# A change to a kernel

A Trainium2 kernel in raw Bass. Each change is traced through the code before it is run; then its result is given, and at the end why.

## The inputs

From the reference program:

~~~python
kernel_name = 'mk_seq_preln_d2_jaxref_r8_1d0784'
~~~

The reference program's inputs, by name, type and shape:

~~~text
L0_attn_x: float32 [2, 1024, 128]
L0_attn_Wq: float32 [128, 128]
L0_attn_Wk: float32 [128, 128]
L0_attn_Wv: float32 [128, 128]
L0_attn_Wo: float32 [128, 128]
L0_attn_W_gamma: float32 [16]
L0_attn_b_gamma: float32 [16]
L0_attn_W_lambda: float32 [16]
L0_attn_b_lambda: float32 [16]
L0_ffn_router_w: float32 [16, 128]
L0_ffn_bias: float32 [16]
L0_ffn_gate_w: float32 [16, 128, 128]
L0_ffn_up_w: float32 [16, 128, 128]
L0_ffn_down_w: float32 [16, 128, 128]
L0_ffn_sh_gate_w: float32 [128, 256]
L0_ffn_sh_up_w: float32 [128, 256]
L0_ffn_sh_down_w: float32 [256, 128]
L1_attn_A: float32 [128, 128]
L1_attn_B: float32 [128, 128]
L1_attn_C: float32 [128, 128]
L1_attn_gamma: float32 [128]
L1_attn_beta: float32 [128]
L1_ffn_q_w: float32 [128, 128]
L1_ffn_q_b: float32 [128]
L1_ffn_k_w: float32 [128, 64]
L1_ffn_k_b: float32 [64]
L1_ffn_v_w: float32 [128, 64]
L1_ffn_v_b: float32 [64]
L1_ffn_o_w: float32 [128, 128]
L1_ffn_o_b: float32 [128]
L1_ffn_router_w: float32 [128, 8]
L1_ffn_router_b: float32 [8]
L1_ffn_w1: float32 [8, 128, 256]
L1_ffn_b1: float32 [8, 256]
L1_ffn_w2: float32 [8, 256, 128]
L1_ffn_b2: float32 [8, 128]
~~~

## The kernel

This version passes the check below. Parts that the changes do not touch are left out, as marked.

~~~python
from contextlib import ExitStack
import concourse.bass as bass
from concourse import mybir
F32 = mybir.dt.float32
I32 = mybir.dt.int32
F16 = mybir.dt.float16
BF16 = mybir.dt.bfloat16
ALU = mybir.AluOpType
ACT = mybir.ActivationFunctionType
AX = mybir.AxisListType.X
B, T, D = 2, 1024, 128
P = 128
NT = B * T // P
TB = T // P
CH = 512
NC = B * T // CH
H1, DK = 16, 8
E0, NG, TKG, K0, NSH = 16, 4, 2, 4, 2
WR = 4
SEG = 256
SEGS = T // SEG
# ... lines 22 to 27 left out
ZSCALE = 64.0
# ... lines 29 to 31 left out
    def __init__(self, eng, sem, base=0):
        self.eng, self.sem, self.base, self.n = eng, sem, base, 0
# ... lines 34 to 52 left out
def moments_step(nc, k, stats, small):
    mean, rstd, dif, cv = (small[:, q, :] for q in range(4))
    if k == 0:
        nc.vector.tensor_tensor(dif, stats[:, :, 1], stats[:, :, 4], ALU.subtract)
# ... lines 57 to 69 left out
def layer_norm(nc, link, dst, src, stats, small, done, n=NT):
# ... lines 71 to 74 left out
    for i in range(n):
        nc.vector.tensor_scalar(dst[:, i, :], src[:, i, :], small[:, 0, i:i + 1], small[:, 1, i:i + 1],
                                ALU.subtract, ALU.mult).then_inc(done, 1)
def seg_tiles(c):
    n = SEG // P
    return [b * TB + c * n + q for b in range(B) for q in range(n)]
def build(nc, a, out):
    ctx = ExitStack()
    with ctx:
        def sb(name, shape, dt=F32):
            return ctx.enter_context(nc.sbuf_tensor(name, shape, dt))
        def sem(name):
            return ctx.enter_context(nc.semaphore(name))
        banks = ctx.enter_context(nc.psum_tensor("banks", [P, 8, 512], F32))
        ps = [banks[:, i, :] for i in range(8)]
        m = {
            "x": sb("x", [P, NT, D]), "xn": sb("xn", [P, NT, D]), "xT": sb("xT", [P, B * T]),
# ... lines 92 to 102 left out
        with ExitStack() as both:
            m["wt"] = both.enter_context(nc.sbuf_tensor("wt", [P, WR, 3, D], F32))
            m["comb"] = both.enter_context(nc.sbuf_tensor("comb", [P, NT, E0], F32))
# ... lines 106 to 112 left out
    def sb(name, shape, dt=F32):
        return own.enter_context(nc.sbuf_tensor(name, shape, dt))
    def sem(name):
        return own.enter_context(nc.semaphore(name))
    return sb, sem
def gated_recurrence(nc, own, a, m, g, ps):
    sb, sem = scoped(nc, own)
# ... lines 120 to 123 left out
    par = sb("par", [P, 4, H1])
    qT = sb("qT", [P, B * T])
    vT = sb("vT", [P, B * T])
    rhoE = sb("rhoE", [P, B * T])
    uT = sb("uT", [P, B * T])
# ... lines 129 to 133 left out
    w = sb("w", [P, 2, T])
    S = sb("S", [P, 2, T])
    qS = sb("qS", [P, 2, T])
    ld_w, ld_p, ld_o = sem("a_ld_w"), sem("a_ld_p"), sem("a_ld_o")
# ... lines 138 to 146 left out
    with nc.Block() as block:
        @block.sync
        def _(sp):
# ... lines 150 to 152 left out
            for k, name in enumerate(("W_gamma", "b_gamma", "W_lambda", "b_lambda")):
                src = a[name].rearrange("(o h) -> o h", o=1)
                sp.dma_start(par[:, k, :], src.broadcast_to([P, H1])).then_inc(ld_p, 16)
        @block.scalar
        def _(act):
            act.dma_start(ident[:], a["ident"]).then_inc(g["ld_id"], 16)
            for k, name in enumerate(("WkT", "WqT", "WvT")):
                act.dma_start(wT[:, (1, 0, 2)[k], :], a[name]).then_inc(ld_w, 16)
# ... lines 161 to 175 left out
            nc.scalar.activation(gat[:, 0:2].rearrange("p k i h -> p (k i h)"),
                                 gat[:, 0:2].rearrange("p k i h -> p (k i h)"), ACT.Tanh, scale=0.5).then_inc(th_done, 1)
# ... lines 178 to 183 left out
        def _(pool):
            pool.wait_ge(ld_w, 48)
# ... lines 186 to 188 left out
            for b in range(B):
                for j in range(DK):
# ... lines 191 to 196 left out
                    nc.gpsimd.tensor_tensor(qS[:, n % 2, :], S[:, n % 2, :], qT[:, T * b:T * b + T],
                                            ALU.mult).then_inc(qS_done, 1)
        @block.tensor
        def _(pe):
# ... lines 201 to 204 left out
            pe.wait_ge(ld_w, 48)
# ... lines 206 to 218 left out
            def key_column(n):
                if n >= 2:
                    pe.wait_ge(w_done, n - 1)
                for h in range(2):
                    c = T * (n // DK) + CH * h
# ... lines 224 to 244 left out
            for n in range(B * DK):
# ... lines 246 to 249 left out
                for i in range(TB):
                    mm = nc.tensor.matmul(ps[4 + 2 * b + i // 4][:, P * (i % 4):P * (i % 4) + P],
                                          qS[:, n % 2, P * i:P * i + P], wo_rep[:, j, :],
                                          start=(j == 0 and i % 4 == 0), stop=(j == DK - 1), skip_group_check=True)
                mm.then_inc(o_ps, 1)
        @block.vector
        def _(ve):
# ... lines 257 to 275 left out
            bc = lambda k: par[:, k, :].rearrange("p (o h) -> p o h", o=1).broadcast_to([P, NT, H1])
# ... lines 277 to 302 left out
            for n in range(B * DK):
                b = n // DK
                ve.wait_ge(k_ps, n + 1)
                for h in range(2):
                    ins = nc.vector.tensor_tensor(w[:, n % 2, CH * h:CH * h + CH],
                                                  uT[:, T * b + CH * h:T * b + CH * h + CH],
# ... lines 309 to 313 left out
                nc.vector.tensor_tensor_scan(S[:, n % 2, :], rhoE[:, T * b:T * b + T], w[:, n % 2, :], 0.0,
# ... lines 315 to 318 left out
def turn_tiles(nc, eng, ps, src, ident, ready, turned, first=0):
# ... lines 320 to 322 left out
def grouped_experts(nc, own, a, m, ps):
    sb, sem = scoped(nc, own)
# ... lines 325 to 327 left out
    rw = sb("b_rw", [P, E0])
    bias = sb("b_bias", [P, E0])
    sc = sb("b_sc", [P, NT, E0])
    s = sb("b_s", [P, NT, E0])
    gs = sb("b_gs", [P, 6, NT, NG])
    rank = sb("b_rank", [P, NT, E0 * E0])
    rk = sb("b_rk", [P, NT, E0])
# ... lines 335 to 337 left out
    ld_c, ld_s, ld_w = sem("b_ld_c"), sem("b_ld_s"), [sem(f"b_ld_w{j}") for j in range(WR)]
    dve, xn_done, xT_ps, xT_done = sem("b_dve"), sem("b_xn"), sem("b_xT_ps"), sem("b_xT")
    logit, esig = sem("b_logit"), sem("b_esig")
    h_ps, u_ps, th_done, hu_done, y_ps, acc_done = (sem("b_" + n) for n in ("h", "u", "th", "hu", "y", "acc"))
    gtmp = sem("b_gtmp")
    SHARED = NSH * NC
    first = xT[:].rearrange("p (b t) -> p b t", b=B)[:, :, 0:SEG]
    with nc.Block() as block:
        @block.sync
        def _(sp):
            sp.dma_start(rw[:], a["router0"]).then_inc(ld_c, 16)
            sp.dma_start(bias[:], a["bias0"].rearrange("(o e) -> o e", o=1).broadcast_to([P, E0])).then_inc(ld_c, 16)
            for k in range(NSH):
                sp.dma_start(wsh[:, k].rearrange("p m c -> p (m c)"), a["moe0"][E0 + k]).then_inc(ld_s, 16)
            w = a["moe0"][0:E0].rearrange("(f k) r c -> k f r c", k=WR)
            for j in range(WR):
                sp.dma_start(wt[:, j].rearrange("p m c -> p (m c)"), w[j, 0]).then_inc(ld_w[j], 16)
            with nc.sync.Fori(1, E0 // WR) as f:
                for j in range(WR):
                    sp.wait_ge(y_ps, f * WR + (SHARED - WR + j + 1))
                    sp.dma_start(wt[:, j].rearrange("p m c -> p (m c)"),
                                 w[j, bass.ds(f, 1)].rearrange("o r c -> r (o c)")).then_inc(ld_w[j], 16)
        @block.scalar
        def _(act):
# ... lines 362 to 365 left out
            nc.scalar.activation(sc[:].rearrange("p i e -> p (i e)"), ps[4][:, 0:NT * E0], ACT.Exp,
                                 scale=-1.0).then_inc(esig, 1)
            nc.scalar.preload_act_table(ACT.Tanh)
            def half_tanh(n, k):
                act.wait_ge(h_ps, n + 1)
                act.wait_ge(hu_done, n + 1)
                nc.scalar.activation(th[:, k, :], ps[k][:], ACT.Tanh, scale=0.5).then_inc(th_done, 1)
            with nc.scalar.Fori(0, (SHARED + E0) // 2) as f:
# ... lines 374 to 376 left out
        def _(pe):
# ... lines 378 to 380 left out
            for i in range(NT):
                mm = nc.tensor.matmul(ps[4][:, E0 * i:E0 * i + E0], xT[:, P * i:P * i + P], rw[:], start=True, stop=True)
# ... lines 383 to 388 left out
            def down(n, k, w):
# ... lines 390 to 394 left out
                mm.then_inc(y_ps, 1)
# ... lines 396 to 401 left out
            pe.wait_ge(ld_w[0], 16)
            up(SHARED, 0, wt[:, 0], first)
            down(SHARED - 1, 1, wsh[:, NSH - 1])
            with nc.tensor.Fori(0, E0 // WR - 1) as f:
                for j in range(WR):
                    nxt = (j + 1) % WR
                    pe.wait_ge(ld_w[nxt], f * 16 + (16 if j + 1 < WR else 32))
                    up(f * WR + (SHARED + j + 1), (j + 1) % 2, wt[:, nxt], first)
                    down(f * WR + (SHARED + j), j % 2, wt[:, j])
            for j in range(WR):
                n = SHARED + E0 - WR + j
                if j + 1 < WR:
                    pe.wait_ge(ld_w[j + 1], 16 * (E0 // WR))
# ... lines 415 to 417 left out
        def _(ve):
# ... lines 419 to 425 left out
            link(nc.vector.reciprocal(flat(sc[:]), flat(sc[:])))
            link(nc.vector.tensor_tensor(s[:], sc[:], bias[:].rearrange("p (o e) -> p o e", o=1).broadcast_to([P, NT, E0]),
                                         ALU.add))
            mem = [flat(s[:]).rearrange("p (i g q) -> p i g q", i=NT, g=NG)[:, :, :, q] for q in range(4)]
            nc.vector.tensor_tensor(gs[:, 0], mem[0], mem[1], ALU.add)
            nc.vector.tensor_tensor(gs[:, 1], mem[2], mem[3], ALU.add)
            nc.vector.tensor_tensor(gs[:, 2], mem[0], mem[1], ALU.max)
            link(nc.vector.tensor_tensor(gs[:, 3], mem[2], mem[3], ALU.max))
            nc.vector.tensor_tensor(gs[:, 0], gs[:, 0], gs[:, 1], ALU.max)
            link(nc.vector.tensor_tensor(gs[:, 4], gs[:, 2], gs[:, 3], ALU.add))
            link(nc.vector.tensor_tensor(gs[:, 0], gs[:, 0], gs[:, 4], ALU.max))
            ranks(nc, link, gs[:, 5], gs[:, 0], rank, NG)
            keep = gs[:, 4]
            link(nc.vector.tensor_scalar(flat(keep), flat(gs[:, 5]), float(TKG), None, ALU.is_lt))
            keep_e = keep.rearrange("p i (g o) -> p (i g) o", o=1).broadcast_to([P, NT * NG, E0 // NG])
            s_g = flat(s[:]).rearrange("p (ig q) -> p ig q", q=E0 // NG)
            link(nc.vector.tensor_tensor(s_g, s_g, keep_e, ALU.mult))
            link(nc.vector.tensor_scalar(flat(keep), flat(keep), 1.0, None, ALU.subtract))
            link(nc.vector.tensor_tensor(s_g, s_g, keep_e, ALU.add))
            ranks(nc, link, rk[:], s[:], rank, E0)
            link(nc.vector.tensor_scalar(flat(rk[:]), flat(rk[:]), float(K0), None, ALU.is_lt))
            link(nc.vector.tensor_tensor(sc[:], sc[:], rk[:], ALU.mult))
            link(nc.vector.tensor_reduce(tot[:], sc[:], AX, ALU.add))
            link(nc.vector.tensor_scalar(tot[:], tot[:], 1e-20, None, ALU.add))
            link(nc.vector.reciprocal(tot[:], tot[:]))
            link(nc.vector.tensor_scalar(tot[:], tot[:], 1.25, None, ALU.mult))
            link(nc.vector.tensor_tensor(comb[:], sc[:], tot[:].rearrange("p (i o) -> p i o", o=1).broadcast_to([P, NT, E0]),
                                         ALU.mult))
            def silu(n, k):
                ve.wait_ge(th_done, n + 1)
                nc.vector.scalar_tensor_tensor(out=act_[:, k, :], in0=th[:, k, :], scalar=1.0, in1=ps[k][:],
                                               op0=ALU.add, op1=ALU.mult).then_inc(gtmp, 1)
                ve.wait_ge(u_ps, n + 1)
                ve.wait_ge(gtmp, n + 1)
                nc.vector.tensor_tensor(act_[:, k, :], act_[:, k, :], ps[2 + k][:], ALU.mult).then_inc(hu_done, 1)
            def accumulate(n, k, tiles, weight):
                ve.wait_ge(y_ps, n + 1)
                ve.wait_ge(acc_done, n + 2)
                for q, i in enumerate(tiles):
                    ins = nc.vector.scalar_tensor_tensor(out=x[:, i, :], in0=ps[4 + k][:, P * q:P * q + P],
                                                         scalar=weight(i), in1=x[:, i, :], op0=ALU.mult, op1=ALU.add)
                ins.then_inc(acc_done, 1)
            def shared(n):
                accumulate(n, n % 2, range(4 * (n % NC), 4 * (n % NC) + 4), lambda i: 0.5)
            def expert(n, k, e):
                accumulate(n, k, seg_tiles(0), lambda i: comb[:, i, bass.ds(e, 1)])
            silu(0, 0)
            for n in range(1, SHARED):
                silu(n, n % 2)
                shared(n - 1)
            silu(SHARED, 0)
            shared(SHARED - 1)
            with nc.vector.Fori(0, E0 // 2 - 1) as f:
                for k in range(2):
                    silu(f * 2 + (SHARED + 1 + k), 1 - k)
                    expert(f * 2 + (SHARED + k), k, f * 2 + k)
            silu(SHARED + E0 - 1, 1)
            expert(SHARED + E0 - 2, 0, E0 - 2)
            expert(SHARED + E0 - 1, 1, E0 - 1)
def ranks(nc, link, out, val, beats, n):
    beats = beats[:, :, 0:n * n].rearrange("p t (i j) -> p t i j", j=n)
    for j in range(n):
        for lo, hi, op in ((0, j + 1, ALU.is_gt), (j + 1, n, ALU.is_ge)):
            if lo == n:
                continue
            ins = nc.vector.tensor_tensor(beats[:, :, lo:hi, j], val[:, :, j:j + 1].broadcast_to([P, NT, hi - lo]),
                                          val[:, :, lo:hi], op)
    link(ins)
    link(nc.vector.tensor_reduce(out, beats, AX, ALU.add))
def gelu_recurrence(nc, own, a, m, ps):
    sb, sem = scoped(nc, own)
    x, xn, xT, stats, small, ident = (m[k] for k in ("x", "xn", "xT", "stats", "small", "ident"))
    wt, comb = m["wt"], m["comb"]
    HALF = 32
    RING = 2 * HALF
    SLOT = RING // WR
    ROUNDS = SEG // RING
    GATE, TANH, UP, GATED, HIDDEN, DOWN, ADD = 0, 2, 4, 3, 7, 10, 12
    wABC = sb("c_w", [P, 3, D])
    A12 = sb("c_A12", [P, 2, D], F16)
# ... lines 506 to 513 stand in the diff
    nx = sb("c_nx", [P, 4, D])
    nxT = sb("c_nxT", [P, B, SEG + RING])
    stats4 = sb("c_stats4", [P, 4, 6])
    small4 = sb("c_small4", [P, 4, 4])
    th = sb("c_th", [P, 4, P])
    hid = sb("c_hid", [P, 4, P])
    hT = sb("c_hT", [P, 4, P])
    yn = sb("c_yn", [P, 4, D])
    xs = sb("c_xs", [P, 4, D])
    hT_in, fy_ps, fm, yn_done, fp, xs_in, fn_done = (sem("c_f_" + n) for n in ("hT", "y", "m", "yn", "p", "xs", "n"))
    ld_a, ld_w = sem("c_lda"), [sem(f"c_ld_w{j}") for j in range(WR)]
    dve, nx_done, nxT_ps, nxT_done, xc_in = (sem("c_" + n) for n in ("dve", "nx", "nxT_ps", "nxT", "xc"))
    zero, split, h1_done, hf_done, h2_done, z_ps, kept = (sem("c_" + n) for n in
# ... lines 527 to 547 stand in the diff
        @block.sync
        def _(sp):
            for k, name in enumerate(("AT", "BT", "CT")):
                sp.dma_start(wABC[:, k, :], a[name]).then_inc(ld_a, 16)
            for k, name in enumerate(("gamma", "beta")):
                sp.dma_start(gb[:, k, :], a[name].rearrange("(o e) -> o e", o=1).broadcast_to([P, D])).then_inc(ld_a, 16)
            att = m["att"]
            for dst, name in (("wqk", "wqk"), ("wv", "wv1"), ("wo", "wo1"), ("idb", "identb")):
                sp.dma_start(att[dst][:], a[name]).then_inc(att["ld_c"], 16)
            for k, name in enumerate(("bqk", "ob1", "rows")):
                sp.dma_start(att["col"][:, k:k + 1], a[name].rearrange("(p o) -> p o", o=1)).then_inc(att["ld_c"], 16)
# ... lines 559 to 570 stand in the diff
            def begin(c):
                act.wait_ge(nxT_ps, c + 1)
                nc.scalar.copy(nxT[:, :, 0:SEG], ps[0][:].rearrange("p (b t) -> p b t", b=B)).then_inc(nxT_done, 1)
            def turn(c, r, beside):
                steps = c * SEG + r * RING
# ... lines 576 to 586 stand in the diff
                        nc.scalar.activation(th[:, 2 * q:2 * q + 2, :].rearrange("p i c -> p (i c)"), ps[q][:, 0:2 * P],
                                             ACT.Tanh, scale=0.5).then_inc(th_done, 2)
# ... lines 589 to 637 stand in the diff
                if GATE <= w < GATE + 4 or UP <= w < UP + 4:
                    up = w >= UP
                    i = w % 4
                    if w == GATE:
                        pe.wait_ge(ld_w[j], c * (16 * (E0 // WR)) + r * 16 + 16)
                    if w in (GATE, GATE + 2):
                        pe.wait_ge(added, before + (2 + i))
                    t = c * SEG + ((i // 2) * T + SEG + P * (i % 2))
                    nc.tensor.matmul(ps[2 * up + i // 2][:, P * (i % 2):P * (i % 2) + P], wt[:, j, int(up), :],
                                     xT[:, bass.ds(t, P)], start=True, stop=True).then_inc(up_ps if up else gate_ps, 1)
                elif DOWN <= w < DOWN + 4:
                    i = w - DOWN
                    pe.wait_ge(hid_done, before + (2 * (i // 2) + 2))
                    nc.tensor.matmul(ps[i // 2][:, P * (i % 2):P * (i % 2) + P], hid[:, i, :], wt[:, j, 2, :],
                                     start=True, stop=True).then_inc(down_ps, 1)
            def begin(c):
                for i in range(4):
                    pe.wait_ge(nx_done, c * 4 + (i + 1))
                    mm = nc.tensor.transpose(ps[0][:, P * i:P * i + P], nx[:, i, :], ident[:])
                mm.then_inc(nxT_ps, 1)
                pe.wait_ge(nxT_done, c + 1)
                for par in range(2):
                    inputs(0, par, par)
            def turn(c, r, beside):
                steps = c * SEG + r * RING
# ... lines 663 to 672 stand in the diff
                    if beside == "experts":
                        beside_step(s, c, r, tiles)
                    if beside == "finished" and F_PRODUCT <= s < F_PRODUCT + 4:
                        i = s - F_PRODUCT
                        pe.wait_ge(hT_in, r + 1)
                        nc.tensor.matmul(ps[0][:, P * i:P * i + P], hT[:, i, :], wABC[:, 2, :],
                                         start=True, stop=True).then_inc(fy_ps, 1)
                    if s in (SLOT - 2, SLOT - 1):
                        inputs(1, s % 2, r * RING + (HALF + s % 2))
# ... lines 682 to 688 stand in the diff
            mm.then_inc(y_ps, 1)
        @block.vector
        def _(ve):
# ... lines 692 to 699 stand in the diff
                for i in range(4):
                    ins = nc.vector.bn_stats(stats4[:, i, :], tiles[i])
                link(ins)
                ln_moments(nc, link, stats4, small4)
                for i in range(4):
                    nc.vector.tensor_scalar(nx[:, i, :], tiles[i], small4[:, 0, i:i + 1], small4[:, 1, i:i + 1],
                                            ALU.subtract, ALU.mult).then_inc(nx_done, 1)
                assert link.n == NORM
            norm(0, Chain(ve, dve), [x[:, i, :] for i in seg_tiles(0)])
            link = Chain(ve, dve, NORM)
            ve.wait_ge(ld_a, 80)
            link(nc.vector.tensor_scalar(wABC[:, 0:2], wABC[:, 0:2], ZSCALE, None, ALU.mult))
            link(nc.vector.tensor_copy(A12[:, 0, :], wABC[:, 0, :]))
            link(nc.vector.tensor_copy(A1f[:], A12[:, 0, :]))
            nc.vector.tensor_tensor(A12[:, 1, :], wABC[:, 0, :], A1f[:], ALU.subtract).then_inc(split, 1)
            LINKS = NORM + link.n
            def beside_step(s, c, r, tiles):
                j, w = s // SLOT, s % SLOT
                before = tiles + 4 * j
                if GATED <= w < GATED + 4:
                    i = w - GATED
                    ve.wait_ge(th_done, before + (2 * (i // 2) + 2))
                    nc.vector.scalar_tensor_tensor(out=hid[:, i, :], in0=th[:, i, :], scalar=1.0,
                                                   in1=ps[i // 2][:, P * (i % 2):P * (i % 2) + P],
                                                   op0=ALU.add, op1=ALU.mult).then_inc(gated, 1)
                elif HIDDEN <= w < HIDDEN + 4:
                    i = w - HIDDEN
                    ve.wait_ge(up_ps, before + (2 * (i // 2) + 2))
                    ve.wait_ge(gated, before + (i + 1))
                    nc.vector.tensor_tensor(hid[:, i, :], hid[:, i, :], ps[2 + i // 2][:, P * (i % 2):P * (i % 2) + P],
                                            ALU.mult).then_inc(hid_done, 1)
                elif ADD <= w < ADD + 4:
                    i = w - ADD
                    if s == ADD:
                        ve.wait_ge(xc_in, c * 3 + 2)
                    ve.wait_ge(down_ps, before + (2 * (i // 2) + 2 + 4 * WR))
                    nc.vector.scalar_tensor_tensor(out=xc[:, i, :], in0=ps[i // 2][:, P * (i % 2):P * (i % 2) + P],
                                                   scalar=cc[:, i, bass.ds(r * WR + j, 1)], in1=xc[:, i, :],
                                                   op0=ALU.mult, op1=ALU.add).then_inc(added, 1)
            def finished_step(s, r):
                before = r * (2 * (MOMENTS + 1))
                for k, (stats_at, norm_at) in enumerate(((F_STATS, F_NORM), (F_STATS2, F_NORM2))):
                    src = lambda i: xs[:, i, :] if k else ps[0][:, P * i:P * i + P]
                    done = before + k * (MOMENTS + 1)
                    if s == stats_at:
                        if k:
                            ve.wait_ge(xs_in, r + 1)
                        else:
                            ve.wait_ge(fy_ps, r * 4 + 4)
                    if stats_at <= s < stats_at + 4:
                        ins = nc.vector.bn_stats(stats4[:, s - stats_at, :], src(s - stats_at))
                        if s == stats_at + 3:
                            ins.then_inc(fm, 1)
                    elif stats_at + 4 <= s < norm_at:
                        step = s - stats_at - 4
                        ve.wait_ge(fm, done + (step + 1))
                        moments_step(nc, step, stats4, small4).then_inc(fm, 1)
                    elif norm_at <= s < norm_at + 4:
                        i = s - norm_at
                        if i == 0:
                            ve.wait_ge(fm, done + (MOMENTS + 1))
                        nc.vector.tensor_scalar((nx if k else yn)[:, i, :], src(i), small4[:, 0, i:i + 1], small4[:, 1, i:i + 1],
                                                ALU.subtract, ALU.mult).then_inc(fn_done if k else yn_done, 1)
            def turn(c, r, beside):
                steps = c * SEG + r * RING
# ... lines 765 to 771 stand in the diff
                        finished_step(s, r)
            def end(c):
                ve.wait_ge(added, c * (4 * E0) + (4 * E0 + 4))
                norm(c + 1, Chain(ve, dve, c * NORM + LINKS), [xc[:, i, :] for i in range(4)])
            chunks(nc.vector, lambda c: None, turn, end)
            link = Chain(ve, dve, LINKS + (SEGS - 1) * NORM)
            tiles = [ps[1][:, P * i:P * i + P] for i in range(4)]
            ve.wait_ge(y_ps, 1)
            for i in range(4):
                ins = nc.vector.bn_stats(stats4[:, i, :], tiles[i])
            link(ins)
            ln_moments(nc, link, stats4, small4)
            ve.wait_ge(xs_in, ROUNDS - 1)
            for i in range(4):
                ins = nc.vector.tensor_scalar(yn[:, i, :], tiles[i], small4[:, 0, i:i + 1], small4[:, 1, i:i + 1],
                                              ALU.subtract, ALU.mult)
            link(ins)
            whole = lambda k: gb[:, k, :].rearrange("p (o e) -> p o e", o=1).broadcast_to([P, 4, D])
            link(nc.vector.tensor_tensor(yn[:], yn[:], whole(0), ALU.mult))
            link(nc.vector.tensor_tensor(yn[:], yn[:], whole(1), ALU.add))
            last = xv[:, SEGS - 1]
            link(nc.vector.tensor_tensor(last, last, pairs(yn), ALU.add))
def attention_experts(nc, own, a, m, ps, out):
    sb, sem = scoped(nc, own)
    e = {
        "mla": sb("d_mla", [P, B * T]),
        "wt": sb("e_wt", [P, 2, 4, D]),
        "b1": sb("e_b1", [P, 2 * E1]),
        "b2": sb("e_b2", [E1, D]),
        "rw": sb("e_rw", [P, E1]),
        "rb": sb("e_rb", [P, E1]),
        "ld_c": sem("e_ld_c"), "ld_w": [sem("e_ld_w0"), sem("e_ld_w1")],
    }
    with ExitStack() as inner:
        attention(nc, inner, a, m, ps, e)
    gelu_experts(nc, own, a, m, ps, e, out)
PARTS = 3
TERMS = ((0, 0), (0, 1), (1, 0), (1, 1), (0, 2), (2, 0))
MAX_ROW = len(TERMS) * KPH
GROUPS = B * NHG
HALVES = 2 * GROUPS
UNITS = 16
ALL_UNITS = HALVES * UNITS
LAG = 20
PV_LAG = 3
NE = 16
EXP_BANKS = 3
NM = 2 * PARTS
ATT_LOADS = 16 * 9
TURN_AT = 6
T_END = ALL_UNITS + LAG + TURN_AT
def selections():
    import numpy as np
    sel = np.zeros((2, H3, KPH, NHG, 2, PARTS, HG, 32), np.float32)
    for h in range(H3):
        for t, parts in enumerate(TERMS):
            for side in range(2):
                for k in range(KPH):
                    sel[side, h, k, h // HG, side, parts[side], h % HG, t * KPH + k] = 1
    return sel.reshape(P, NHG * 2 * PARTS * P)
SPREADS = [(n, side, h) for n in range(GROUPS) for side in (1, 0) for h in range(2)]
def half_of(unit):
    g, u = unit // UNITS, unit % UNITS
    return g, g // 2, g % 2, u
def pair_uses():
    maxima, turns, n = {}, {}, 0
    for t in range(T_END):
        if t < ALL_UNITS:
            maxima[t] = n
            n += 1
        g = (t - LAG - UNITS - TURN_AT) / UNITS
        if g >= 0 and g == int(g):
            turns[int(g)] = n
            n += 1
    turns[HALVES - 1] = n
    return maxima, turns
def slot_uses():
    spreads, rows, exps, n = {}, {}, {}, 0
    for i in range(4):
        spreads[i] = n
# ... lines 852 to 869 left out
def attention(nc, own, a, m, ps, e):
    sb, sem = scoped(nc, own)
    x, xn, xT, stats, small, ident = (m[k] for k in ("x", "xn", "xT", "stats", "small", "ident"))
    banks, mla = m["banks"], e["mla"]
    wqk, wv, wo, col, vb, sel, idb = (m["att"][k] for k in ("wqk", "wv", "wo", "col", "vb", "sel", "idb"))
    ld_c = m["att"]["ld_c"]
    NORMED = seg_tiles(SEGS - 1)
    CHUNKS = (0, 2, 1, 3)
    assert not [i for i in NORMED if i // 4 in CHUNKS[:2]]
    qk = sb("d_qk", [P, B * T])
    part = sb("d_part", [P, PARTS, B * T], BF16)
    vall = sb("d_vall", [P, GROUPS, TB, HG, KPH])
    vs = sb("d_vs", [P, 2, TB, HG, 32])
    rows = sb("d_rows", [P, 2, GROUPS, T], BF16)
# ... lines 884 to 893 left out
    qk_ps, qk_done, split, v_ps, v_done, hs_in = (sem("d_" + n) for n in ("qk_ps", "qk", "split", "v_ps", "v", "hs"))
# ... lines 895 to 904 left out
    with nc.Block() as block:
        @block.sync
        def _(sp):
            w = a["moe1"].rearrange("(f k) r c -> k f r c", k=2)
            for k in range(2):
                sp.dma_start(e["wt"][:, k].rearrange("p m c -> p (m c)"), w[k, 0]).then_inc(e["ld_w"][k], 16)
# ... lines 911 to 914 left out
        def _(act):
# ... lines 916 to 943 left out
            def exponent(op):
# ... lines 945 to 947 left out
                nc.scalar.activation(ex[:, op % NE, :], slot(EXPS[op])[:], ACT.Exp, scale=0.5).then_inc(slot_out, 1)
# ... lines 949 to 974 left out
        def _(pool):
            nc.gpsimd.memset(vs[:], 1.0).then_inc(vs_done, 1)
            nc.gpsimd.memset(mrow[:].rearrange("p k s h c -> p (k s h c)"), 0.0).then_inc(ready, 1)
            for c in range(NC // B, NC):
                pool.wait_ge(qk_done, CHUNKS.index(c) + 1)
                at = slice(CH * c, CH * c + CH)
                for k in range(PARTS):
                    nc.gpsimd.tensor_copy(part[:, k, at], qk[:, at]).then_inc(split_b, 1)
                    if k < PARTS - 1:
                        pool.wait_ge(split_b, PARTS * (c - NC // B) + k + 1)
                        nc.gpsimd.tensor_tensor(qk[:, at], qk[:, at], part[:, k, at], ALU.subtract).then_inc(rest_b, 1)
                        pool.wait_ge(rest_b, (PARTS - 1) * (c - NC // B) + k + 1)
            pool.wait_ge(xn_done, len(NORMED))
            lastv = lambda t: t[:].rearrange("p (b c q) d -> p c b q d", b=B, q=SEG // P)[:, SEGS - 1]
# ... lines 989 to 993 left out
            def maxima_to_rows(g):
# ... lines 995 to 1000 left out
                for p in range(PARTS):
                    pool.wait_ge(mrow_done, NM * g + 2 * p + 1)
                    nc.gpsimd.tensor_copy(part_of(p), top).then_inc(mrow_done, 1)
                    if p < PARTS - 1:
                        pool.wait_ge(mrow_done, NM * g + 2 * p + 2)
                        nc.gpsimd.tensor_tensor(top, top, part_of(p), ALU.subtract).then_inc(mrow_done, 1)
# ... lines 1007 to 1014 left out
        def _(pe):
# ... lines 1016 to 1043 left out
            def spread(i):
                n, side, h = SPREADS[i]
                c = (n // NHG) * T + CH * h
# ... lines 1047 to 1049 left out
                for k in range(PARTS):
                    if i < 4:
                        pe.wait_ge(split, PARTS * (c // CH) + k + 1)
# ... lines 1053 to 1055 left out
            def scores(unit):
# ... lines 1057 to 1062 left out
                at = CH * qh + P * tile
                for j in range(2):
                    r = 32 * (2 * heads + j)
                    mm = nc.tensor.matmul(ps[pair(use) + j][:], rows[r:r + 32, 0, n, at:at + P],
# ... lines 1067 to 1069 left out
            def q_and_max(g):
# ... lines 1071 to 1073 left out
                nc.tensor.matmul(out[:], idb[:], rows[:, 0, g // 2, CH * (g % 2):CH * (g % 2) + CH],
                                 start=True, stop=False, skip_group_check=True)
                for i in range(4):
                    mm = nc.tensor.matmul(out[:, P * i:P * i + P], mrow[:, g % 2, i].rearrange("p h c -> p (h c)"), idb[:],
                                          start=False, stop=True, skip_group_check=True)
                mm.then_inc(slot_ps, 1)
            def weights(unit):
                g, n, qh, u = half_of(unit)
                at = P * (u // 2)
                if u == 0:
                    pe.wait_ge(slot_out, QROWS[g] + 1)
                for j in range(2):
# ... lines 1086 to 1088 left out
                    nc.tensor.matmul(slot(use)[:], rows[r:r + 32, 1, n, at:at + P], qm[r:r + 32, g % 2, :],
                                     start=True, stop=True, tile_position=(r, 0)).then_inc(slot_ps, 1)
            def values(k):
# ... lines 1092 to 1098 left out
                for piece in range(2):
                    c = 256 * piece
                    for hh in range(HG):
                        mm = nc.tensor.matmul(ps[7][32 * hh:32 * hh + 32, c:c + 256], vs[:, n % 2, tt, hh, :],
                                              ex[:, (HG * k + hh) % NE, c:c + 256], start=(tt == 0 and piece == 0),
                                              stop=(tt == TB - 1), tile_position=(0, 32 * hh), skip_group_check=True)
# ... lines 1105 to 1139 left out
        def _(ve):
# ... lines 1141 to 1145 left out
            for q, i in enumerate(NORMED):
                nc.vector.tensor_scalar(xn[:, i, :], x[:, i, :], small[:, 0, q:q + 1], small[:, 1, q:q + 1],
                                        ALU.subtract, ALU.mult).then_inc(xn_done, 1)
            for c in range(NC // B):
                ve.wait_ge(qk_done, CHUNKS.index(c) + 1)
                at = slice(CH * c, CH * c + CH)
                for k in range(PARTS):
                    nc.vector.tensor_copy(part[:, k, at], qk[:, at]).then_inc(split, 1)
                    if k < PARTS - 1:
                        ve.wait_ge(split, PARTS * c + k + 1)
                        link(nc.vector.tensor_tensor(qk[:, at], qk[:, at], part[:, k, at], ALU.subtract))
# ... lines 1157 to 1197 left out
def gelu_experts(nc, own, a, m, ps, e, out):
    sb, sem = scoped(nc, own)
    x, ident = m["x"], m["ident"]
    mla, wt, b1, b2, rw, rb = (e[k] for k in ("mla", "wt", "b1", "b2", "rw", "rb"))
    ld_c, ld_w = e["ld_c"], e["ld_w"]
# ... lines 1203 to 1207 left out
    combT = sb("e_combT", [E1, B * T])
# ... lines 1209 to 1211 left out
    cT_ps, cT_done, b_ps, b_in, h_ps, act_done, y_ps, acc_done = (
        sem("e_" + n) for n in ("cT_ps", "cT", "b_ps", "b_in", "h", "act", "y", "acc"))
    with nc.Block() as block:
        @block.sync
        def _(sp):
            w = a["moe1"].rearrange("(f k) r c -> k f r c", k=2)
            with nc.sync.Fori(1, E1 // 2) as f:
                for k in range(2):
                    sp.wait_ge(y_ps, f * (2 * NC) + ((k - 1) * NC + 2))
                    sp.dma_start(wt[:, k].rearrange("p m c -> p (m c)"),
                                 w[k, bass.ds(f, 1)].rearrange("o r c -> r (o c)")).then_inc(ld_w[k], 16)
# ... lines 1223 to 1228 left out
        def _(act):
# ... lines 1230 to 1232 left out
            nc.scalar.preload_act_table(ACT.Gelu)
# ... lines 1234 to 1236 left out
            def expert(n, k, turned=None):
                nc.scalar.copy(b1e[:, k], b1[:, bass.ds(n * 2, 2)]).then_inc(b_cur, 1)
                act.wait_ge(b_cur, n + 1)
                for c in range(NC):
                    act.wait_ge(y_ps, n * NC + (c + 1))
                    for h in range(2):
                        act.wait_ge(h_ps, n * (2 * NC) + (2 * c + h + 1))
                        nc.scalar.activation(act_[:, c % 2, h, :], ps[2 * (c % 2) + h][:], ACT.Gelu,
# ... lines 1245 to 1247 left out
            with nc.scalar.Fori(0, E1 // 2 - 1) as f:
# ... lines 1249 to 1253 left out
        def _(pe):
# ... lines 1255 to 1264 left out
            def down(n, k, c):
# ... lines 1266 to 1271 left out
                mm.then_inc(y_ps, 1)
# ... lines 1273 to 1278 left out
            def b2_product(c):
# ... lines 1280 to 1282 left out
                for i in range(4):
                    at = CH * c + P * i
                    mm = nc.tensor.matmul(ps[6 + c % 2][:, P * i:P * i + P], combT[:, at:at + P], b2[:], start=True, stop=True)
                mm.then_inc(b_ps, 1)
            def expert(n, k, after, beside=None):
                down(n, k, 0)
                for c in range(1, NC + 1):
                    if c + 1 < NC:
                        up(n, k, c + 1)
                    elif after is not None:
                        if c + 1 == NC:
                            pe.wait_ge(ld_w[1 - k], after)
# ... lines 1295 to 1299 left out
            pe.wait_ge(ld_w[0], 16)
            up(FIRST, 0, 0)
            up(FIRST, 0, 1)
            with nc.tensor.Fori(0, E1 // 2 - 1) as f:
# ... lines 1304 to 1309 left out
        def _(ve):
            link = Chain(ve, dve)
            flat = lambda t: t.rearrange("p i e -> p (i e)")
            nc.vector.memset(rk[:], 0.0).then_inc(y_ps, 2)
# ... lines 1314 to 1320 left out
            nc.vector.tensor_tensor(pr[:], pr[:], wide(tot[:], E1), ALU.subtract).then_inc(arg, 1)
# ... lines 1322 to 1334 left out
            def expert(n, last=False):
                for c in range(NC):
                    ve.wait_ge(y_ps, n * NC + (c + 3))
                    for i in range(4 * c, 4 * c + 4):
                        ins = nc.vector.scalar_tensor_tensor(out=x[:, i, :], in0=ps[4 + c % 2][:, P * (i % 4):P * (i % 4) + P],
                                                             scalar=pr[:, i, bass.ds(n, 1)], in1=x[:, i, :],
# ... lines 1341 to 1347 left out
            with nc.vector.Fori(0, E1 - 1) as n:
                expert(n)
            expert(E1 - 1, last=True)
def kernel(**inputs):
# ... lines 1352 to 1356 left out
    arrays = {
        "x": i["L0_attn_x"],
        "WqT": i["L0_attn_Wq"].T, "WkT": i["L0_attn_Wk"].T, "WvT": i["L0_attn_Wv"].T, "WoT": i["L0_attn_Wo"].T,
# ... lines 1360 to 1362 left out
        "AT": i["L1_attn_A"].T, "BT": i["L1_attn_B"].T, "CT": i["L1_attn_C"].T,
# ... lines 1364 to 1370 left out
        "b1T": i["L1_ffn_b1"].reshape(16, 128).T, "b2": i["L1_ffn_b2"],
        "router1": i["L1_ffn_router_w"], "rb1": i["L1_ffn_router_b"],
        "router0": i["L0_ffn_router_w"].T, "bias0": i["L0_ffn_bias"],
# ... lines 1374 to 1386 left out
~~~

## The check

Each version is built for the chip and then run in the instruction-level simulator with its race detector on. The run must end, and the outputs must be finite and agree with the reference within bounds. A version can fail by a data race, a semaphore race, a deadlock, NaN or inf, wrong values, a read of memory that it has not written, or a refusal by the build. The simulator fills memory that was never written with NaN and refuses most reads of bytes that still belong to an earlier tile.

## Change 1, to the kernel above

~~~diff
--- before.py
+++ after.py
@@ -506,8 +506,8 @@
     A1f = sb("c_A1f", [P, D])
     gb = sb("c_gb", [P, 2, D])
     h1 = sb("c_h1", [P, RING, B], F16)
+    hq = sb("c_hq", [P, RING, B], F16)
     h2 = sb("c_h2", [P, RING, B], F16)
-    hf = sb("c_hf", [P, RING, B])
     hall = sb("c_hall", [P, B, T])
     xc = sb("c_xc", [P, 4, D])
     cc = sb("c_cc", [P, 4, E0])
@@ -527,21 +527,25 @@
                                                          ("zero", "split", "h1", "hf", "h2", "z", "kept"))
     gate_ps, up_ps, down_ps, th_done, gated, hid_done, added = (sem("c_" + n) for n in
                                                                ("gate", "up", "down", "th", "gated", "hid", "added"))
-    y_ps = sem("c_y")
+    y_ps, guess_ps, hq_done = sem("c_y"), sem("c_guess"), sem("c_hq")
     xv = x[:].rearrange("p (b c q) d -> p c b q d", b=B, q=SEG // P)
     xnv = xn[:].rearrange("p (b c q) d -> p c b q d", b=B, q=SEG // P)
     cv = comb[:].rearrange("p (b c q) e -> p c b q e", b=B, q=SEG // P)
     pairs = lambda t: t[:].rearrange("p (b q) d -> p b q d", b=B)
     F_PRODUCT, F_STATS, F_NORM, F_STATS2, F_NORM2 = 2, 7, 25, 37, 55
     assert F_STATS + 4 + MOMENTS == F_NORM and F_STATS2 + 4 + MOMENTS == F_NORM2 and F_NORM2 + 4 <= RING
+    HF, GUESS = 64, 128
+    def column(s, at):
+        bank, at = 4 + 2 * (s // HALF) + s % 2, at + B * (s % HALF // 2)
+        return ps[bank][:, at:at + B]
     def chunks(engine, begin, turn, end):
-        with engine.Fori(0, SEGS - 1) as c:
+        for c in range(SEGS - 1):
             begin(c)
-            with engine.Fori(0, ROUNDS) as r:
+            for r in range(ROUNDS):
                 turn(c, r, "experts")
             end(c)
         begin(SEGS - 1)
-        with engine.Fori(0, ROUNDS - 1) as r:
+        for r in range(ROUNDS - 1):
             turn(SEGS - 1, r, "finished")
         turn(SEGS - 1, ROUNDS - 1, None)
     with nc.Block() as block:
@@ -559,12 +563,12 @@
             sp.dma_start(att["vb"][:], a["vb1"].rearrange("(o e) -> o e", o=1).broadcast_to([P, LAT])).then_inc(att["ld_c"], 16)
             sp.dma_start(att["sel"][:].rearrange("p g s k c -> p (g s k c)"), a["sel"]).then_inc(att["ld_c"], 16)
             w = a["moe0"][0:E0].rearrange("(f k) r c -> k f r c", k=WR)
-            with nc.sync.Fori(0, SEGS - 1) as c:
-                with nc.sync.Fori(0, E0 // WR) as f:
+            for c in range(SEGS - 1):
+                for f in range(E0 // WR):
                     for j in range(WR):
                         sp.wait_ge(down_ps, c * (4 * E0) + f * (4 * WR) + 4 * (j + 1))
                         sp.dma_start(wt[:, j].rearrange("p m c -> p (m c)"),
-                                     w[j, bass.ds(f, 1)].rearrange("o r c -> r (o c)")).then_inc(ld_w[j], 16)
+                                     w[j, f:f + 1].rearrange("o r c -> r (o c)")).then_inc(ld_w[j], 16)
         @block.scalar
         def _(act):
             nc.scalar.preload_act_table(ACT.Gelu)
@@ -576,11 +580,12 @@
                 tiles = c * (4 * E0) + r * (4 * WR)
                 for s in range(RING):
                     if s % HALF == 0:
-                        act.wait_ge(kept, c * (2 * ROUNDS) + r * 2 + (s // HALF + 1))
-                    z = ps[4 + 2 * (s // HALF) + s % 2][:, B * (s % HALF // 2):B * (s % HALF // 2) + B]
+                        act.wait_ge(kept, c * (4 * ROUNDS) + r * 4 + 2 * (s // HALF + 1))
+                    act.wait_ge(guess_ps, steps + (s + 1))
+                    nc.scalar.activation(h1[:, s, :], column(s, GUESS), ACT.Gelu, scale=1.0 / ZSCALE).then_inc(h1_done, 1)
                     act.wait_ge(z_ps, steps + (s + 1))
-                    nc.scalar.activation(h1[:, s, :], z, ACT.Gelu, scale=1.0 / ZSCALE).then_inc(h1_done, 1)
-                    nc.scalar.activation(hf[:, s, :], z, ACT.Gelu, scale=1.0 / ZSCALE).then_inc(hf_done, 1)
+                    nc.scalar.activation(column(s, HF), column(s, 0), ACT.Gelu, scale=1.0 / ZSCALE).then_inc(hf_done, 1)
+                    nc.scalar.activation(hq[:, s, :], column(s, 0), ACT.Gelu, scale=1.0 / ZSCALE).then_inc(hq_done, 1)
                     if beside == "experts" and s % SLOT in (TANH, TANH + 2):
                         q = (s % SLOT - TANH) // 2
                         act.wait_ge(gate_ps, tiles + (4 * (s // SLOT) + 2 * q + 2))
@@ -589,49 +594,39 @@
             chunks(nc.scalar, begin, turn, lambda c: None)
         @block.gpsimd
         def _(pool):
-            nc.gpsimd.memset(hall[:, 0, 0:2], 0.0).then_inc(kept, 2)
+            nc.gpsimd.memset(hall[:, 0, 0:2], 0.0).then_inc(kept, 4)
             link = Chain(pool, fp)
             whole = lambda k: gb[:, k, :].rearrange("p (o e) -> p o e", o=1).broadcast_to([P, 4, D])
-            def keep_half(c, r, k):
-                pool.wait_ge(hf_done, c * SEG + r * RING + HALF * (k + 1))
-                nc.gpsimd.tensor_copy(hall[:, :, bass.ds(c * SEG + r * RING + k * HALF, HALF)],
-                                      hf[:, HALF * k:HALF * k + HALF, :].rearrange("p t b -> p b t")).then_inc(kept, 1)
             for c in range(SEGS - 1):
                 pool.wait_ge(nx_done, c * 4 + 4)
                 if c:
                     pool.wait_ge(xc_in, 3 * c)
                 nc.gpsimd.tensor_copy(pairs(xc), xv[:, c + 1]).then_inc(xc_in, 1)
                 nc.gpsimd.tensor_copy(pairs(cc), cv[:, c + 1]).then_inc(xc_in, 1)
-                with nc.gpsimd.Fori(0, ROUNDS) as r:
-                    for k in range(2):
-                        keep_half(c, r, k)
                 pool.wait_ge(added, c * (4 * E0) + (4 * E0 + 4))
                 nc.gpsimd.tensor_copy(xv[:, c + 1], pairs(xc)).then_inc(xc_in, 1)
             pool.wait_ge(xc_in, 3 * (SEGS - 1))
             pool.wait_ge(ld_a, 80)
             for r in range(ROUNDS - 1):
-                pool.wait_ge(kept, 2 + 2 * ROUNDS * (r + 1))
+                pool.wait_ge(kept, 4 + 4 * ROUNDS * (r + 1))
                 nc.gpsimd.tensor_copy(hT[:].rearrange("p (b q) c -> p b (q c)", b=B), hall[:, :, SEG * r:SEG * r + SEG]).then_inc(hT_in, 1)
                 pool.wait_ge(yn_done, 4 * r + 4)
                 link(nc.gpsimd.tensor_tensor(yn[:], yn[:], whole(0), ALU.mult))
                 link(nc.gpsimd.tensor_tensor(yn[:], yn[:], whole(1), ALU.add))
                 nc.gpsimd.tensor_tensor(pairs(xs), pairs(yn), xv[:, r], ALU.add).then_inc(xs_in, 1)
-                keep_half(SEGS - 1, r, 0)
                 pool.wait_ge(fn_done, 4 * r + 4)
                 nc.gpsimd.tensor_copy(xnv[:, r], pairs(nx))
                 pool.wait_ge(xs_in, r + 1)
                 link(nc.gpsimd.tensor_tensor(xv[:, r], pairs(xs), pairs(nx), ALU.add))
-                keep_half(SEGS - 1, r, 1)
-            for k in range(2):
-                keep_half(SEGS - 1, ROUNDS - 1, k)
         @block.tensor
         def _(pe):
             pe.wait_ge(zero, 2)
             pe.wait_ge(split, 1)
             def inputs(k, par, t0):
-                nc.tensor.matmul(ps[4 + 2 * k + par][:, 0:HALF], wABC[:, 1, :],
-                                 nxT[:].rearrange("p b t -> p t b")[:, bass.ds(t0, HALF // 2, step=2), :],
-                                 start=True, stop=True, skip_group_check=True)
+                for at in (GUESS, 0):
+                    nc.tensor.matmul(ps[4 + 2 * k + par][:, at:at + HALF], wABC[:, 1, :],
+                                     nxT[:].rearrange("p b t -> p t b")[:, bass.ds(t0, HALF // 2, step=2), :],
+                                     start=True, stop=True, skip_group_check=True)
             def beside_step(s, c, r, tiles):
                 j, w = s // SLOT, s % SLOT
                 before = tiles + 4 * j
@@ -663,10 +658,13 @@
                 tiles = c * (4 * E0) + r * (4 * WR)
                 for s in range(RING):
                     prev = (s - 1) % RING
-                    z = ps[4 + 2 * (s // HALF) + s % 2][:, B * (s % HALF // 2):B * (s % HALF // 2) + B]
+                    z = column(s, 0)
                     pe.wait_ge(h1_done, steps + (s + 1))
                     nc.tensor.matmul(z, A12[:, 1, :], h1[:, prev, :], start=False, stop=True, skip_group_check=True)
                     nc.tensor.matmul(z, A12[:, 0, :], h1[:, prev, :], start=False, stop=True, skip_group_check=True)
+                    pe.wait_ge(hq_done, steps + (s + 1))
+                    nc.tensor.matmul(column(s, GUESS), A12[:, 0, :], hq[:, prev, :], start=False, stop=True,
+                                     skip_group_check=True).then_inc(guess_ps, 1)
                     pe.wait_ge(h2_done, steps + (s + 1))
                     nc.tensor.matmul(z, A12[:, 0, :], h2[:, prev, :], start=False, stop=True,
                                      skip_group_check=True).then_inc(z_ps, 1)
@@ -682,7 +680,7 @@
                     if beside and s in (3 * SLOT - 2, 3 * SLOT - 1):
                         inputs(0, s % 2, r * RING + (RING + s % 2))
             chunks(nc.tensor, begin, turn, lambda c: None)
-            pe.wait_ge(kept, T // HALF + 2)
+            pe.wait_ge(kept, 2 * (T // HALF) + 4)
             for q, i in enumerate(seg_tiles(SEGS - 1)):
                 hp = hall[:].rearrange("p b t -> p (b t)")[:, P * i:P * i + P]
                 mm = nc.tensor.matmul(ps[1][:, P * q:P * q + P], hp, wABC[:, 2, :], start=True, stop=True)
@@ -692,8 +690,8 @@
             NORM = 15
             nc.vector.memset(h1[:, RING - 1, :], 0.0).then_inc(h1_done, 1)
             nc.vector.memset(h2[:, RING - 1, :], 0.0).then_inc(h2_done, 1)
-            nc.vector.memset(nxT[:, :, SEG:SEG + RING], 0.0)
-            nc.vector.memset(hf[:, RING - 1, :], 0.0).then_inc(zero, 2)
+            nc.vector.memset(hq[:, RING - 1, :], 0.0).then_inc(hq_done, 1)
+            nc.vector.memset(nxT[:, :, SEG:SEG + RING], 0.0).then_inc(zero, 2)
             nc.vector.memset(th[:], 0.0).then_inc(down_ps, 4 * WR)
             nc.vector.memset(hid[:], 0.0).then_inc(added, 4)
             def norm(n, link, tiles):
@@ -765,7 +763,13 @@
                 tiles = c * (4 * E0) + r * (4 * WR)
                 for s in range(RING):
                     ve.wait_ge(hf_done, steps + (s + 1))
-                    nc.vector.tensor_tensor(h2[:, s, :], hf[:, s, :], h1[:, s, :], ALU.subtract).then_inc(h2_done, 1)
+                    nc.vector.tensor_tensor(h2[:, s, :], column(s, HF), h1[:, s, :], ALU.subtract).then_inc(h2_done, 1)
+                    if s % HALF == HALF - 1:
+                        for par in range(2):
+                            at = c * SEG + r * RING + (s - (HALF - 1)) + par
+                            nc.vector.tensor_copy(hall[:, :, bass.ds(at, HALF // 2, step=2)],
+                                                  ps[4 + 2 * (s // HALF) + par][:, HF:HF + HALF]
+                                                  .rearrange("p (t b) -> p b t", b=B)).then_inc(kept, 1)
                     if beside == "experts":
                         beside_step(s, c, r, tiles)
                     elif beside == "finished":
~~~

### Trace

1. Hunks in order.
 - Buffers: `hf` (SBUF, F32) goes and `hq` (SBUF, F16) comes.
 - Semaphores `guess_ps` and `hq_done` are added. `column(s, at)` maps to banks 4 to 7, with offsets 0, `HF`=64 and `GUESS`=128. `chunks` becomes unrolled.
 - sync: the weight loops are unrolled, and `w[j, f:f + 1]` replaces the dynamic index.
 - scalar: the `kept` thresholds double. `h1` now comes from the GUESS column, `hf` goes to the PSUM column HF, and `hq` is a third activation.
 - gpsimd: the `kept` initial value is 4 and `keep_half` is gone.
 - tensor: `inputs` makes two matmuls per bank, a guess matmul is added, and the final `kept` wait changes.
 - vector: the memsets change, `h2` reads the PSUM HF column, and the `hall` copies are added.

2. Sizes and banks. HALF=32, RING=64, B=2. For s=0, `column(s, 0)` is bank 4 columns 0:2. For s=31 it is bank 5 columns 30:32, for s=32 bank 6 columns 0:2, and for s=63 bank 7 columns 30:32. HF takes 64:96 and GUESS 128:160, inside 512 and disjoint. PSUM writes by ScalarE are F32, which is legal. SBUF shrinks: `hf` took 512 bytes per partition and `hq` takes 256. No GpSimd operand lies in PSUM.

3. Do the `kept` counts hold? GpSimd's memset gives 4, and each round gives 2 halves times 2 parities, so 4. ROUNDS is 256/64 = 4.
 - ScalarE waits at c=0, r=0 for 2 at s=0 and 4 at s=32, both met by the memset.
 - At r=1, s=0 it waits for 6, that is bank 4/5 copies of round 0. At s=32 it waits for 8, the bank 6/7 copies.
 - In the last turn (c=3, r=3) it waits for 48+12+2 = 62 and 64. The initial 4 plus 60 completed increments gives 64.
 - The final PE wait is 2·32+4 = 68, and the total is 4 + 16·4 = 68.
 - GpSimd waits for 4 + 16(r+1), so 20 at r=0: segment 0 is complete.
 DVE's first increment needs `hf_done`, hence ScalarE past its first `kept` wait, hence the memset. The two increment sources do not mix, and the memset of `hall[:, 0, 0:2]` is ordered before the DVE copies.

4. Is `hq[:, RING - 1, :]` written before use? VectorE's memset increments `hq_done` to 1. PE at s=0 waits `steps + 1` = 1 and reads slot 63. After `hq` of step 0, `hq_done` is 2 and s=1 waits for 2. The same offset of one appears for `h1_done` and `h2_done`. `zero` now follows the `nxT` memset. ScalarE overwrites `hq[s]` a round later, far behind PE's read at s+1, through `z_ps`. The deadlock question closes: PE(s) needs h1, hq and h2 of s-1, and ScalarE(s) needs guess and then z of s.

5. When does `inputs` refill a bank? For k=0 it is issued at s=46 and 47, after the matmuls that wait `h2_done` for steps 45 and 46. VectorE issued the `hall` copies of banks 4 and 5 right after h2 of step 31 and before h2 of step 32, and its queue is strict FIFO. Completion is less clear than issue, but `h2_done` increments fire on completion of later instructions. The refill therefore has its distance.

6. What do the accumulate bits say? `inputs` runs `for at in (GUESS, 0)` with `start=True` on both. The Trainium skill's PSUM page states that a first matmul clears the bits of the whole 2 KiB bank in the quadrants written, not only its own columns. After the first matmul the bits of 128:160 are set. The second sets 0:32 and clears 128:160. The guess matmul then runs with `start=False` on clear bits and overwrites. GUESS at s becomes A1·hq of s-1 without the B·x term. z itself keeps its input.

7. What does that do to the values? `h1` becomes gelu of an incomplete argument. `h2 = hf - h1` corrects it, but now as a large F16 difference, and `A12[:, 1]` multiplies `h1` only. So the state loses its two-part precision: an error near 2^-12 of the difference each step instead of near 2^-22. The result stays finite. Whether it exceeds the bound cannot be formed from printed lines. This is a possible wrong-values fault, noted and carried to the end.

8. Which engines meet in one bank within a step? Take s=2, bank 4. PE issues, in order: the two h1 matmuls on z, the guess matmul with `.then_inc(guess_ps, 1)`, `pe.wait_ge(h2_done, steps + (s + 1))`, then the h2 matmul into `column(2, 0)`, bank 4, all partitions. ScalarE does `act.wait_ge(guess_ps, steps + (s + 1))` with 3 and reads `column(2, GUESS)`, bank 4, all partitions.

9. Is anything between ScalarE's GUESS read and PE's last z matmul? PE's wait is for `h2_done` 3, the h2 of step 1. That h2 comes from VectorE after hf of step 1, which precedes ScalarE's hq of step 1 and hence the guess of step 2. It does not depend on `h1` of step 2. PE next waits on that `h1` only at s=3. In the other direction, ScalarE waits `z_ps` only after its GUESS read has been issued. So a TensorE write and a ScalarE read of bank 4 in the same quadrants have no order. The columns differ (4:6... for z are 2:4, for GUESS 130:132), yet the skill's PSUM page says disjoint columns of one bank × quadrant still collide and that guarding goes by bank.

10. Could timing keep them apart? h2 of step 1 runs on VectorE beside hq of step 1 on ScalarE, so its semaphore is up at about the time the guess matmul is issued. The h2 matmul then follows the guess matmul closely, just when ScalarE starts. The overlap repeats each step.

11. Another pair: ScalarE writes HF with `hf_done` and then issues hq, reading `column(s, 0)` in that bank. VectorE, released by `hf_done`, reads `column(s, HF)` there. Nothing orders the two reads, and the skill counts ScalarE against VectorE reads of one bank × quadrant as a collision as well. Formerly `hf` was in SBUF and ScalarE read z alone, PE having moved to the other parity's bank; that separation is gone.

12. Weighing. Counts, lifetimes and deadlock close. The cleared GUESS bits may shift values beyond the bound, but that shows only at the final comparison. The bank conflicts of steps 9 and 11 arise in the first steps of the recurrence on any schedule, as unordered accesses by two engines. The forecast is a race report on a PSUM bank, with wrong values as the second possibility.

Verdict before the run: it fails with a data race (chance of passing: 10 in 100).

### Result

The version failed with a data race.

~~~text
PsumBankConflict: PSUM bank conflict (core 0): Activation READ(banks) and the earlier PE WRITE(banks) both use PSUM bank 4, partitions 0-31, and nothing orders them: the earlier instruction is PE instruction #420 and engine Activation is only synchronized with PE instructions through #419.
Prior Instruction I-6960 :  PE Matmult wait:S[c_h2]>=1 out=[dt.float32@banks_set+2048:[[4096, 128], [1, 2]]] in=[dt.float16@c_h2_set+126:[[128, 128], [1, 2]], dt.float16@c_A12_set:[[256, 128], [1, 128]]] start_tensor_calc=False stop_tensor_calc=True tile_size=(128, 128) tile_position=(0, 0)  update:S[c_z]++1
Current Instruction I-1528 : ACT Activation wait:S[c_guess]>=1 out=[dt.float16@c_h1_set:[[128, 128], [1, 2]]] in=[dt.float32@banks_set+2176:[[4096, 128], [1, 2]], 0, 0.015625, 0] func=ActivationFunctionType.Gelu  update:S[c_h1]++1
~~~

## Trying a fix

Steps 8 and 9 found this pair: PE #420 is step 0's h2 matmul at 2048, bank 4 column 0; Activation reads GUESS at 2176, column 128, synchronized through guess matmul #419. The patch swaps GUESS's parity, returns `hf` to SBUF for step 11, and keeps step 6's bits.

~~~diff
--- before.py
+++ after.py
@@ -508,4 +508,5 @@
     h1 = sb("c_h1", [P, RING, B], F16)
     hq = sb("c_hq", [P, RING, B], F16)
+    hf = sb("c_hf", [P, RING, B])
     h2 = sb("c_h2", [P, RING, B], F16)
     hall = sb("c_hall", [P, B, T])
@@ -535,7 +536,7 @@
     F_PRODUCT, F_STATS, F_NORM, F_STATS2, F_NORM2 = 2, 7, 25, 37, 55
     assert F_STATS + 4 + MOMENTS == F_NORM and F_STATS2 + 4 + MOMENTS == F_NORM2 and F_NORM2 + 4 <= RING
-    HF, GUESS = 64, 128
+    GUESS = 128
     def column(s, at):
-        bank, at = 4 + 2 * (s // HALF) + s % 2, at + B * (s % HALF // 2)
+        bank, at = 4 + 2 * (s // HALF) + (s + int(at == GUESS)) % 2, at + B * (s % HALF // 2)
         return ps[bank][:, at:at + B]
     def chunks(engine, begin, turn, end):
@@ -585,5 +586,5 @@
                     nc.scalar.activation(h1[:, s, :], column(s, GUESS), ACT.Gelu, scale=1.0 / ZSCALE).then_inc(h1_done, 1)
                     act.wait_ge(z_ps, steps + (s + 1))
-                    nc.scalar.activation(column(s, HF), column(s, 0), ACT.Gelu, scale=1.0 / ZSCALE).then_inc(hf_done, 1)
+                    nc.scalar.activation(hf[:, s, :], column(s, 0), ACT.Gelu, scale=1.0 / ZSCALE).then_inc(hf_done, 1)
                     nc.scalar.activation(hq[:, s, :], column(s, 0), ACT.Gelu, scale=1.0 / ZSCALE).then_inc(hq_done, 1)
                     if beside == "experts" and s % SLOT in (TANH, TANH + 2):
@@ -624,8 +625,8 @@
             pe.wait_ge(split, 1)
             def inputs(k, par, t0):
-                for at in (GUESS, 0):
+                for at, t in ((GUESS, t0 + 1 - 2 * par), (0, t0)):
                     nc.tensor.matmul(ps[4 + 2 * k + par][:, at:at + HALF], wABC[:, 1, :],
-                                     nxT[:].rearrange("p b t -> p t b")[:, bass.ds(t0, HALF // 2, step=2), :],
-                                     start=True, stop=True, skip_group_check=True)
+                                     nxT[:].rearrange("p b t -> p t b")[:, bass.ds(t, HALF // 2, step=2), :],
+                                     start=(at == GUESS), stop=True, skip_group_check=True)
             def beside_step(s, c, r, tiles):
                 j, w = s // SLOT, s % SLOT
@@ -764,11 +765,9 @@
                 for s in range(RING):
                     ve.wait_ge(hf_done, steps + (s + 1))
-                    nc.vector.tensor_tensor(h2[:, s, :], column(s, HF), h1[:, s, :], ALU.subtract).then_inc(h2_done, 1)
+                    nc.vector.tensor_tensor(h2[:, s, :], hf[:, s, :], h1[:, s, :], ALU.subtract).then_inc(h2_done, 1)
                     if s % HALF == HALF - 1:
-                        for par in range(2):
-                            at = c * SEG + r * RING + (s - (HALF - 1)) + par
-                            nc.vector.tensor_copy(hall[:, :, bass.ds(at, HALF // 2, step=2)],
-                                                  ps[4 + 2 * (s // HALF) + par][:, HF:HF + HALF]
-                                                  .rearrange("p (t b) -> p b t", b=B)).then_inc(kept, 1)
+                        at = c * SEG + r * RING + s - (HALF - 1)
+                        nc.vector.tensor_copy(hall[:, :, bass.ds(at, HALF)],
+                                              hf[:, s - (HALF - 1):s + 1, :].rearrange("p t b -> p b t")).then_inc(kept, 2)
                     if beside == "experts":
                         beside_step(s, c, r, tiles)
~~~

PE finishes z while ScalarE reads the guess in the other parity's bank; h1_done and hq_done order each return to it. VectorE no longer reads banks 4 to 7. The guess keeps its B·x term, with x taken at the swapped parity. kept still gains two per half. Risks are 512 more SBUF bytes per partition and an ordering in the left-out lines that formerly rested on GpSimd's copies. Chance of passing: 80 in 100.

The patched version passed the check.

The pass shows that the simulator no longer finds a conflict; the patched version was not run on a chip. The reported pair is still unordered: step 0's h2 matmul writes bank 4 while ScalarE may read step 0's guess, which now lies in bank 5. The patch cures the fault: the guess is still read before the full sum is ready, and no wait was added. It gives up the PSUM copy of `hf` and the two parity copies into `hall`, for 512 bytes of SBUF per partition. Neither `start=(at == GUESS)` nor the move of `hf` was tested alone. The try's risk about the left-out lines cannot be checked by reading; only the pass speaks for them.

## Why change 1 failed

The deciding rule, from the message and the Trainium skill's PSUM page, is that two engines that access one bank and quadrant at the same time collide even at disjoint columns. Before the change parity protected these lines: while ScalarE read z of one step, PE wrote z of the next step in the other bank. A guess column in z's own bank broke that.

A chip would be harmed too: that page gives `PSUM_COLLISION` and mostly wrong data for colliding reads.

The trace in hindsight. Steps 8 and 9 decided it. Their s=2 case has the same shape as the reported s=0 pair, where the `h2_done` wait is met by a memset.

Step 9 has a slip: "4:6... for z are 2:4". At s=2 z is 2:4 only; 4:6 belongs to s=4. Step 10 on timing and the error sizes in step 7 are estimates.

The results do not settle two further findings. Step 6's cleared GUESS bits follow from the skill's PSUM page; in the patched version only the first matmul of each `inputs` call has `start=True`, so the second clears nothing. Step 11's ScalarE and VectorE reads of one bank were not named by the message; the patched version keeps that value in `hf`, in SBUF.

To carry over. When a change puts a second accumulated column in a PSUM bank and signals it early, list every later TensorE write to that bank and find a wait that orders each one after the other engine's read. Where no wait does, add one or move the column to a bank that TensorE does not write meanwhile, as the patch does. Also check whether a second `start=True` there clears the first column's bits.
